# Two-layer LSTM SAGE aggregation followed by normalisation and a relational graph convolution

A Trainium2 kernel in raw Bass, and a series of changes to it. Each change is traced through the code, then its result is given.

For each of two layers the kernel runs an LSTM over the 33 neighbour positions of 512 nodes, then adds the SAGE linear terms, and a relational graph convolution follows. A step's input comes from rows of `x` turned on `pe`, from a one-hot product on `pe`, or from rows of a projected `gate_table` that `pool` gathers from DRAM into five rotating sets of `rows` slots. `pe` accumulates gates in the PSUM tensors `gates` and `work` from fp16 high and low parts, `act` evaluates the nonlinearities, and `dve` updates cell and hidden state. The engines run separate instruction streams and are ordered by counted semaphores such as `gates1`, `projected`, `table_taken` and `xg_hi_ready`.

## The inputs

The reference program's inputs, by name, type and shape:

~~~text
x: float32 [512, 128]
src: int32 [16896]
dst: int32 [16896]
edge_type_3: int32 [16896]
edge_weight: float32 [16896]
L0_gnn_conv1_wih: float32 [512, 128]
L0_gnn_conv1_whh: float32 [512, 128]
L0_gnn_conv1_bih: float32 [512]
L0_gnn_conv1_bhh: float32 [512]
L0_gnn_conv1_wl: float32 [128, 128]
L0_gnn_conv1_bl: float32 [128]
L0_gnn_conv1_wr: float32 [128, 128]
L0_gnn_conv2_wih: float32 [512, 128]
L0_gnn_conv2_whh: float32 [512, 128]
L0_gnn_conv2_bih: float32 [512]
L0_gnn_conv2_bhh: float32 [512]
L0_gnn_conv2_wl: float32 [128, 128]
L0_gnn_conv2_bl: float32 [128]
L0_gnn_conv2_wr: float32 [128, 128]
L1_gnn_weight: float32 [3, 128, 128]
~~~

## The kernel

This version passes the check below. Parts that the changes do not touch are left out, as marked.

~~~python
from contextlib import ExitStack
import numpy as np
import concourse.bass as bass
from concourse import mybir
F32 = mybir.dt.float32
F16 = mybir.dt.float16
I32 = mybir.dt.int32
ACT = mybir.ActivationFunctionType
ALU = mybir.AluOpType
P = 128
H_SCALE = 2.0 ** 8
W_SCALE = 2.0 ** 7
G_SCALE = H_SCALE * W_SCALE
X_SCALE = 2.0 ** 4
WX_SCALE = G_SCALE / X_SCALE
EPS = 1e-5
LO = 32
WARM = 18
STEPS = 33
MODES = ("XXP" + "GGGP" * 6 + "G" * 6, "PPP" + "GGGP" * 6 + "G" * 6)
GATE_I, GATE_F, GATE_G, GATE_O = range(4)
BANKS = ((GATE_I, GATE_F), (GATE_G, GATE_O))
def build_program(nc, x, src, rel, turned_x, direct_rows, step_columns, src_cols, rel_cols, dst_cols, norm_cols,
                  bias_columns, bias_rows, turned_wih, turned_whh, turned_lin, bl, rgcn_w, out):
    N, C = x.shape
    E = src.shape[0]
    T = E // N
    NR = rgcn_w.shape[0]
    K = N // P
    G = 4 * C
    HN = N // 2
    DEEP, XDEEP = 5, 2
    def steps_of(modes):
        return [(l, t) for l in range(2) for t in range(T) if MODES[l][t] in modes]
# ... lines 35 to 37 left out
    PICKED = sorted({t for _, t in by_pick}, key=lambda t: (t < 2, t))
    tabled = [l for l in range(2) if "G" in MODES[l]]
    SLOTS = DEEP * K if by_rows else 12
    def of_x(l, t):
        return MODES[l][t] in "XP"
    def x_turn(l, t):
        return from_x.index((l, t))
    def x_slot(l, t, k):
        return by_x.index((l, t)) % XDEEP * K + k
    def x_fills(l, t):
        return by_x.index((l, t)) // XDEEP + 1
    def row_slot(l, t, k):
        return by_rows.index((l, t)) % DEEP * K + k
    def row_fills(l, t):
        return by_rows.index((l, t)) // DEEP + 1
    TILES = E // P
    NM = 12
    GR = NM // 2
    BLOCKS = TILES // NM + 1
    SIZES = (GR,) + (NM,) * (BLOCKS - 2) + (TILES - GR - NM * (BLOCKS - 2),)
    ENDS = ((0, GR),) + ((0, GR, NM),) * (BLOCKS - 2) + ((0, 4, 6),)
    PE_TILES = (6, 5, 4, 5, 4, 5, 4, 5, 4, 5, 5, 4)
    NPE, NG = max(PE_TILES), max(size - by_pe for size, by_pe in zip(SIZES, PE_TILES))
    FIRST = tuple(sum(SIZES[:c]) for c in range(BLOCKS))
    PE_FIRST = tuple(sum(PE_TILES[:c]) for c in range(BLOCKS + 1))
    PT = PE_FIRST[BLOCKS]
    GT = TILES - PT
    PICK_BLOCKS = (0, 5, 9, BLOCKS)
    PICK_PIECES = (3, 4, 1)
    AHEAD = 4
    UNDER_WAY, EDGES_UNDER_WAY = 3, 2
    assert C == P and len(PE_TILES) == BLOCKS and N == G and NM <= SLOTS and T == STEPS
    assert MODES[1][:2] == "PP" and MODES[0][:2] == "XX" and 2 in PICKED
    gate_table = [nc.dram_tensor(f"gate_table{l}", (N, G), F32, kind="Internal").ap() for l in range(2)]
    msg_table = nc.dram_tensor("msg_table", (N, NR * C), F32, kind="Internal").ap()
    msg_rows = msg_table.rearrange("n (r c) -> (n r) c", c=C)
    code_table = nc.dram_tensor("code_table", (PT, P), F16, kind="Internal").ap()
    with ExitStack() as ctx:
        early, recurrent_only = ctx.enter_context(ExitStack()), ctx.enter_context(ExitStack())
        def sb_early(name, shape, dt):
            return early.enter_context(nc.sbuf_tensor(name, shape, dt))
        def sb_recurrent(name, shape, dt):
            return recurrent_only.enter_context(nc.sbuf_tensor(name, shape, dt))
        def sb(name, shape, dt):
            return ctx.enter_context(nc.sbuf_tensor(name, shape, dt))
        def sem(name):
            return ctx.enter_context(nc.semaphore(name))
        def pair(name):
            return [sem(f"{name}_{h}") for h in range(2)]
        gates = ctx.enter_context(nc.psum_tensor("gates", [P, 2, 2, 2 * HN], F32))
        work = ctx.enter_context(nc.psum_tensor("work", [P, 4, 512], F32))
        gate_bank = [gates[:, b // 2, b % 2, :] for b in range(4)]
        table_bank = [[gate_bank[2], gate_bank[3], work[:, 2, :], work[:, 3, :]],
                      [gate_bank[0], gate_bank[1], gate_bank[2], work[:, 2, :]]]
        row_bank = [work[:, 0, :], work[:, 1, :]]
        sage_bank = [work[:, 2, 0:HN], work[:, 1, 0:HN]]
        x_bank = [gate_bank[3][:, 0:HN], work[:, 3, 0:HN]]
        pick_pair = {(1, 1): (gate_bank[3], work[:, 3, :])}
        sum_bank = [work[:, b, 0:HN] for b in (3, 2)]
        o_bank = [work[:, b, 0:HN] for b in (2, 3)]
        turned_bank = [work[:, b, 0:HN] for b in (1, 0)]
        whhT = [sb_early(f"whhT{l}", [P, G], F32) for l in range(2)]
        lin_in = sb_early("lin_in", [P, 4, C], F32)
        src_direct = sb_early("src_direct", [P, len(PICKED), N], I32)
        bias_in = sb_early("bias_in", [2, 2, G], F32)
        early.close()
        pick_onehot = [sb("pick_onehot0", [P, K, PE_FIRST[PICK_BLOCKS[1]] * P], F16)]
        msg_hi = sb("msg_hi", [P, AHEAD, GR, C], F16)
        wih_hi = [sb_recurrent(f"wih_hi{l}", [P, G], F16) for l in (1, 0)][::-1]
        wih_lo = [sb_recurrent(f"wih_lo{l}", [P, G], F16) for l in range(2)]
        src_onehot = sb_recurrent("src_onehot", [P, len(PICKED), K, N], F16)
        x_hi = sb_recurrent("x_hi", [P, K, C], F16)
        x_lo = sb_recurrent("x_lo", [P, K, C], F16)
# ... lines 111 to 166 left out
        whh_hi = [sb(f"whh_hi{l}", [P, G], F16) for l in range(2)]
        whh_lo = [sb(f"whh_lo{l}", [P, G], F16) for l in range(2)]
        linT = sb("linT", [P, 4, C], F32)
        rows = sb("rows", [P, SLOTS, G], F32)
        table_sb = rows[:, 0:K, :]
        h_full = sb("h_full", [P, 2, HN], F32)
        h_hi = sb("h_hi", [P, 2, HN], F16)
        h_lo = sb("h_lo", [P, 2, HN], F16)
        h1T = sb("h1T", [P, N], F32)
        pause = sb("pause", [P, 256], F32)
        stats = sb("stats", [P, K, 6], F32)
        mean_var = sb("mean_var", [P, K, 2], F32)
        eps_col = sb("eps_col", [P, 1], F32)
        std = sb("std", [P, K], F32)
        rstd = sb("rstd", [P, K], F32)
        rgcn_hi = sb("rgcn_hi", [P, NR * C], F16)
        rgcn_lo = sb("rgcn_lo", [P, NR * C], F16)
        dst_onehot = [rows[:, s // 2, s % 2 * (G // 2):(s % 2 + 1) * (G // 2)].bitcast(F16) for s in range(2 * NM)]
        code = sb("code", [P, PT * P], F16)
# ... lines 186 to 194 left out
        bl_loaded = sem("bl_loaded")
        rgcn_loaded = sem("rgcn_loaded")
        nodes_loaded = sem("nodes_loaded")
        edges_loaded = sem("edges_loaded")
        code_computed = sem("code_computed")
        code_stored = sem("code_stored")
        code_loaded = sem("code_loaded")
        ident_ready = sem("ident_ready")
        eps_ready = sem("eps_ready")
        paused = sem("paused")
        iota_ready = sem("iota_ready")
        edge_ready = sem("edge_ready")
        bias_zeroed = sem("bias_zeroed")
        bias_ready = sem("bias_ready")
        src_rows_loaded = pair("src_rows_loaded")
        onehot_built = sem("onehot_built")
        src_first_loaded = sem("src_first_loaded")
        rows_turned = sem("rows_turned")
        x_hi_ready = sem("x_hi_ready")
        x_lo_ready = sem("x_lo_ready")
        wih_hi_ready = sem("wih_hi_ready")
        wih_lo_ready = sem("wih_lo_ready")
        x_turned = sem("x_turned")
        x_gathered = [sem(f"x_gathered_{part}") for part in ("hi", "lo")]
        xg_hi_ready = sem("xg_hi_ready")
        xg_lo_ready = sem("xg_lo_ready")
# ... lines 221 to 223 left out
        warm_ready = sem("warm_ready")
        projected = sem("projected")
        table_taken = pair("table_taken")
        table_stored = sem("table_stored")
# ... lines 228 to 275 left out
        def tiles_of(c):
            return [(True, n) for n in range(PE_TILES[c])] + [(False, n) for n in range(SIZES[c] - PE_TILES[c])]
        def pool_first(c):
            return FIRST[c] - PE_FIRST[c]
        def edge_column(c, m):
            by_pe, n = tiles_of(c)[m]
            column = PE_FIRST[c] + n if by_pe else PT + pool_first(c) + n
            return slice(column, column + 1)
        def slot_fills(c, n):
            return sum(SIZES[b] - PE_TILES[b] > n for b in range(c % 2, c + 1, 2))
        def pick_region(c):
            region = sum(c >= b for b in PICK_BLOCKS[1:])
            return region, PE_FIRST[c] - PE_FIRST[PICK_BLOCKS[region]]
        def pick_parts(c):
            half = (PE_TILES[c] + 1) // 2
            return (0, half), (half, PE_TILES[c])
        product_bank = [gate_bank[0], gate_bank[1], work[:, 0, :], work[:, 2, :], work[:, 3, :], gate_bank[2]]
        def product_banks(c):
            return product_bank if c + 1 < BLOCKS else [*product_bank[:3], gate_bank[2]]
        def relation(c, n, r):
            return product_banks(c)[n][:, r * C:(r + 1) * C]
        def groups():
            return [(k, *group) for k, group in enumerate((c, first, end) for c, ends in enumerate(ENDS)
                                                          for first, end in zip(ends, ends[1:]))]
        def apart(t):
            return 3 <= t < T - 1
# ... lines 302 to 306 left out
        def steps_apart(l, t):
            return sum(apart(u) for u in range(T)) * l + sum(apart(u) for u in range(t + 1))
        def table_owner(k):
            return 0 if k in (0, 3) else 1
        def picked_to(l, t, part):
            return pick_pair.get((l, t), (work[:, 0, :], work[:, 1, :]))[part]
        def landing(l, t, k):
            turn = fetched.index((l, t))
            return landed[turn % DEEP * K + k], 16 * (turn // DEEP + 1)
        def steps_done(l, t):
            return l * T + t + 1
        def store_half(engine, h):
            engine.wait_ge(result_ready, 2 * (h + 1))
            engine.dma_start(out[h * HN:(h + 1) * HN, :].rearrange("(k p) c -> p k c", p=P),
                             result[:, 2 * h:2 * (h + 1), :]).then_inc(result_stored, 16)
        block = ctx.enter_context(nc.Block())
        @block.sync
        def _(sp):
            def store_chunk(l, k):
                sp.wait_ge(table_taken[table_owner(k)], tabled.index(l) * (K // 2) + k // 2 + 1)
                sp.dma_start(gate_table[l][k * P:(k + 1) * P, :], table_sb[:, k, :]).then_inc(table_stored, 16)
            def load_rows(wanted, part):
                sp.dma_start(src_direct[:, wanted, :].rearrange("p e n -> p (e n)"),
                             direct_rows[wanted, :].rearrange("e n -> (e n)").partition_broadcast(P)
                             ).then_inc(src_rows_loaded[part], 16)
# ... lines 332 to 338 left out
            if 0 in tabled:
                for k in range(K):
                    store_chunk(0, k)
                sp.wait_ge(table_stored, 16 * K)
            else:
                sp.wait_ge(rows_turned, 4)
# ... lines 345 to 374 left out
        def _(pool):
            pool.memset(ident[:, :], 0.0).then_inc(ident_ready, 1)
            pool.wait_ge(ident_ready, 1)
            pool.affine_select(out=ident[:, :], in_=ident[:, :], compare_op=ALU.not_equal, fill=1.0, base=0,
                               pattern=[[-1, P]], channel_multiplier=1).then_inc(ident_ready, 1)
            pool.iota(node_iota_i[:, :], pattern=[[1, N]], base=0, channel_multiplier=0).then_inc(iota_ready, 1)
            pool.iota(block_iota_i[:, :], pattern=[[P, K]], base=0, channel_multiplier=1).then_inc(iota_ready, 1)
            pool.wait_ge(iota_ready, 2)
            pool.tensor_copy(block_iota[:, :], block_iota_i[:, :]).then_inc(iota_ready, 1)
            pool.memset(eps_col[:, :], EPS).then_inc(eps_ready, 1)
            pool.wait_ge(src_first_loaded, 16)
            issued = [(l, t, k) for l, t in fetched for k in range(K)]
            for l, t in fetched:
                if (l, t) == (0, 2):
                    pool.wait_ge(src_loaded, 16)
                by_x_row = MODES[l][t] == "X"
                if by_x_row:
                    turn = by_x.index((l, t))
                    if turn >= XDEEP:
                        pool.wait_ge(rows_turned, 2 * (turn - XDEEP + 1))
                else:
                    turn = by_rows.index((l, t))
                    if turn == 0 or by_rows[turn - 1][0] != l:
                        pool.wait_ge(table_stored, 16 * K * (tabled.index(l) + 1))
                    if turn >= DEEP:
                        pool.wait_ge(gates1[1], steps_done(*by_rows[turn - DEEP]))
                for k in range(K):
                    at = issued.index((l, t, k))
                    if at >= UNDER_WAY:
                        pool.wait_ge(*landing(*issued[at - UNDER_WAY]))
                    target, table = ((x_rows[:, x_slot(l, t, k), :], x) if by_x_row
                                     else (rows[:, row_slot(l, t, k), :], gate_table[l]))
                    if at > 0:
                        pool.memset(pause[:, :], 0.0).then_inc(paused, 1)
                        pool.wait_ge(paused, at)
                    pool.indirect_dma_start(target, None, table, bass.IndirectOffsetOnAxis(src_steps[:, t, k:k + 1], axis=0)
                                            ).then_inc(landing(l, t, k)[0], 16)
            pool.wait_ge(edge_ready, 2)
            pool.wait_ge(msg_stored, 16 * K)
            asked = [(c, n) for c in range(BLOCKS) for n in range(SIZES[c] - PE_TILES[c])]
            for c in range(BLOCKS):
                for n in range(SIZES[c] - PE_TILES[c]):
                    if c >= 3:
                        pool.wait_ge(rows_taken, pool_first(c - 2) + min(n + 1, SIZES[c - 2] - PE_TILES[c - 2]))
                    if pool_first(c) + n >= EDGES_UNDER_WAY:
                        landed, tile = asked[pool_first(c) + n - EDGES_UNDER_WAY]
                        pool.wait_ge(edge_rows_in[landed % 2][tile], 16 * slot_fills(landed, tile))
                    pool.indirect_dma_start(
                        edge_rows[:, c % 2, n, :], None, msg_rows,
                        bass.IndirectOffsetOnAxis(msg_index[:, pool_first(c) + n:pool_first(c) + n + 1], axis=0)
                        ).then_inc(edge_rows_in[c % 2][n], 16)
        @block.scalar
        def _(act):
# ... lines 428 to 432 left out
            def high_of_wih(l):
                act.wait_ge(wih_loaded[l], 16)
                act.activation(wih_hi[l][:, :], wihT[l][:, :], ACT.Copy, scale=WX_SCALE).then_inc(wih_hi_ready, 1)
            def high_of_x(half, nodes):
                act.activation(x_hi[:, half, :].rearrange("p k c -> p (k c)"), nodes, ACT.Copy, scale=X_SCALE
                               ).then_inc(x_hi_ready, 1)
            def take_x(l, t):
                i = x_turn(l, t)
                if MODES[l][t] == "X":
                    act.wait_ge(rows_turned, 2 * (by_x.index((l, t)) + 1))
                    act.activation(xg_hi[:, i % 2, :], row_bank[i % 2], ACT.Copy, scale=X_SCALE).then_inc(xg_hi_ready, 2)
                else:
                    act.wait_ge(x_gathered[0], by_pick.index((l, t)) + 1)
                    act.activation(xg_hi[:, i % 2, :], picked_to(l, t, 0), ACT.Copy).then_inc(xg_hi_ready, 2)
            def take_half(h):
                act.wait_ge(rows_turned, h + 1)
                act.activation(xg_hi[:, 0, h * HN:(h + 1) * HN], row_bank[h][:, 0:HN], ACT.Copy,
                               scale=X_SCALE).then_inc(xg_hi_ready, 1)
            def table_part(l, k):
                act.wait_ge(projected, tabled.index(l) * K + k + 1)
                act.activation(table_sb[:, k, :], table_bank[l][k], ACT.Copy, scale=G_SCALE).then_inc(table_taken[0], 1)
            high_of_wih(0)
            if 0 in tabled:
# ... lines 456 to 463 left out
            def tanh_of_cell(h, counted):
                act.wait_ge(c_ready[h], counted)
                act.activation(tanh_c[:, h, :], cell[:, h, :], ACT.Tanh).then_inc(tanh_ready[h], 1)
            def high_of_h(h, counted):
                act.wait_ge(h_full_ready[h], counted)
                act.activation(h_hi[:, h, :], h_full[:, h, :], ACT.Copy).then_inc(h_hi_ready[h], 1)
            def gates_i_f(h, counted):
                act.wait_ge(gates0[h], counted)
                act.activation(act_if[:, h, :], gates[:, h, 0, :], ACT.Sigmoid, scale=1 / G_SCALE).then_inc(if_ready[h], 1)
# ... lines 473 to 478 left out
            def gate_g(h, counted, bias):
                act.wait_ge(gates1[h], counted)
                act.activation(act_g[:, h, :], gates[:, h, 1, 0:HN], ACT.Tanh, scale=1 / G_SCALE, bias=bias
                               ).then_inc(g_ready[h], 1)
            def gate_o(l, t, h, bias):
                if apart(t):
                    act.wait_ge(gates_o[h], steps_apart(l, t))
                act.activation(act_o[:, h, :], gate_place(t, h, GATE_O), ACT.Sigmoid, scale=1 / G_SCALE, bias=bias
                               ).then_inc(o_ready[h], 1)
            act.wait_ge(cols_ready, 1)
            for l in range(2):
                for t in range(T):
# ... lines 491 to 512 left out
                    if t == 0:
# ... lines 514 to 521 left out
                        gate_o(l, t, 1, bias_o[1])
                    else:
                        i_f(1)
                        gate_g(1, now, bias_g[1])
                        tanh_of_cell(0, now)
                        gate_o(l, t, 1, bias_o[1])
                        if t + 1 < T:
                            high_of_h(0, now)
                    tanh_of_cell(1, now)
                    if l == 0 and t == 0:
                        take_x(0, 1)
                def sage_relu(h):
                    act.wait_ge(sage_done, h + 1)
                    act.activation(h1T[:, h * HN:(h + 1) * HN], sage_bank[h], ACT.Relu,
                                   bias=bl1_col[:, :]).then_inc(h1T_ready, 1)
                if l == 0:
                    act.wait_ge(bl_loaded, 48)
                    sage_relu(0)
                    sage_relu(1)
                    for h in range(2):
                        act.wait_ge(x_turned, h + 1)
                        high_of_x(slice(2 * h, 2 * h + 2), x_bank[h])
                    if 1 in tabled:
                        if 0 in tabled:
                            act.wait_ge(table_stored, 16 * K)
                        table_part(1, 0)
                        table_part(1, 3)
                    take_x(1, 0)
                    take_x(1, 1)
            act.preload_act_table(ACT.Sqrt)
            act.wait_ge(tanh_ready[1], 2 * T)
            act.wait_ge(turned_sum_done, 1)
            act.activation(yT[:, 0:HN], turned_bank[0], ACT.Copy).then_inc(yT_ready[0], 1)
            def norm_std(counted):
                act.wait_ge(ln, counted)
                act.activation(std[:, :], mean_var[:, :, 1], ACT.Sqrt, bias=eps_col[:, :]).then_inc(ln_std, 1)
            act.wait_ge(eps_ready, 1)
            norm_std(2 * K)
            def take_table(k):
                act.wait_ge(msg_projected, k + 1)
                act.activation(table2_sb[:, k, :], gate_bank[k][:, 0:NR * C], ACT.Copy, scale=rstd[:, k:k + 1]
                               ).then_inc(msg_taken[0], 1)
            def high_of_x2(half):
# ... lines 565 to 581 left out
            for k, c, first, end in groups():
# ... lines 583 to 599 left out
                if not last_by_pe:
                    act.wait_ge(rows_taken, pool_first(c) + last + 1)
                if first == 0:
                    act.wait_ge(relations_added, PE_FIRST[c + 1])
                act.activation(msg_hi[:, k % AHEAD, 0:end - first, :], msg_full[:, k % 2, 0:end - first, :], ACT.Copy).then_inc(msg_hi_ready, 1)
                if c == 0:
                    take_picked(1)
            act.wait_ge(msg_free, len(groups()))
            for h in range(2):
                act.activation(aggT[:, h * HN:(h + 1) * HN], work[:, 1, h * HN:(h + 1) * HN], ACT.Relu
# ... lines 610 to 616 left out
        def _(dve):
            def high_of_whh(l):
                dve.wait_ge(whh_loaded[l], 16)
                dve.tensor_scalar(whh_hi[l][:, :], whhT[l][:, :], W_SCALE, None,
                                  op0=ALU.mult).then_inc(whh_hi_ready, 1)
            def low_of_wih(l):
                dve.wait_ge(wih_hi_ready, l + 1)
                dve.scalar_tensor_tensor(wih_lo[l][:, :], wihT[l][:, :], WX_SCALE, wih_hi[l][:, :],
                                         op0=ALU.mult, op1=ALU.subtract).then_inc(wih_lo_ready, 1)
            def low_of_x(half, nodes, counted):
                dve.wait_ge(x_hi_ready, counted)
                dve.scalar_tensor_tensor(x_lo[:, half, :].rearrange("p k c -> p (k c)"), nodes, X_SCALE,
                                         x_hi[:, half, :].rearrange("p k c -> p (k c)"),
                                         op0=ALU.mult, op1=ALU.subtract).then_inc(x_lo_ready, 1)
            def low_of_whh(l):
                dve.wait_ge(whh_hi_ready, l + 1)
                dve.scalar_tensor_tensor(whh_lo[l][:, :], whhT[l][:, :], W_SCALE, whh_hi[l][:, :],
                                         op0=ALU.mult, op1=ALU.subtract).then_inc(whh_lo_ready, 1)
            def take_x(l, t):
                i = x_turn(l, t)
                if MODES[l][t] == "X":
                    dve.wait_ge(xg_hi_ready, 2 * (i + 1))
                    dve.scalar_tensor_tensor(xg_lo[:, i % 2, :], row_bank[i % 2], X_SCALE, xg_hi[:, i % 2, :],
                                             op0=ALU.mult, op1=ALU.subtract).then_inc(xg_lo_ready, 2)
                else:
                    dve.wait_ge(x_gathered[1], by_pick.index((l, t)) + 1)
                    dve.tensor_copy(xg_lo[:, i % 2, :], picked_to(l, t, 1)).then_inc(xg_lo_ready, 2)
            def take_half(h):
# ... lines 645 to 648 left out
            def build_onehot(e, blocks):
                dve.wait_ge(iota_ready, 3)
                dve.wait_ge(src_rows_loaded[min(e, 1)], 16)
                for b in blocks:
                    ins = dve.tensor_scalar(src_onehot[:, e, b, :], src_direct[:, e, :], block_iota[:, b:b + 1], None,
                                            op0=ALU.is_equal)
                    if b == K - 1:
                        ins.then_inc(onehot_built, 1)
# ... lines 657 to 660 left out
            def low_of_bias(l):
                dve.wait_ge(bias_ready, 2 * tabled.index(l) + 1)
                dve.tensor_tensor(bias_parts[LO:LO + 2, l, :], bias_in[:, l, :], bias_parts[0:2, l, :],
                                  ALU.subtract).then_inc(bias_ready, 1)
# ... lines 665 to 672 left out
            low_of_wih(0)
            def table_part(l, k):
                dve.wait_ge(projected, tabled.index(l) * K + k + 1)
                dve.tensor_scalar(table_sb[:, k, :], table_bank[l][k], G_SCALE, None, op0=ALU.mult).then_inc(table_taken[1], 1)
            dve.wait_ge(cols_loaded, 16)
            dve.tensor_tensor(bias_cols[:, :, :], bias_in_cols[:, :, 0, :], bias_in_cols[:, :, 1, :], ALU.add
# ... lines 679 to 693 left out
            def centre_weights():
                dve.wait_ge(mean_ready, 1)
                dve.tensor_tensor(rgcn_centred[:, :], rgcn_sb[:, :, :].rearrange("p r c -> p (r c)"),
                                  work[:, 0, 0:NR * C], ALU.subtract).then_inc(centred_ready, 1)
            def new_h(h, counted):
                dve.wait_ge(tanh_ready[h], counted)
# ... lines 700 to 711 left out
            def first_cell(h):
                dve.wait_ge(g_ready[h], l * T + 1)
                dve.tensor_tensor(cell[:, h, :], act_if[:, h, 0:HN], act_g[:, h, :], ALU.mult).then_inc(c_ready[h], 1)
            def build_picks(blocks):
                if l == 1:
                    for b in blocks:
                        build_pick(0, b)
# ... lines 719 to 725 left out
                dve.wait_ge(ig_ready[h], step)
                dve.tensor_tensor(cell[:, h, :], prod_ig[:, h, :], prod_fc[:, h, :], ALU.add
                                  ).then_inc(c_ready[h], 1)
            def before_steps(l):
                if l == 1:
                    centre_weights()
                    for h in range(2):
                        dve.wait_ge(x_hi_ready, h + 2)
                        low_of_x(slice(2 * h, 2 * h + 2), x_bank[h], 2 + h)
                    if 1 in tabled:
                        if 0 in tabled:
                            dve.wait_ge(table_stored, 16 * K)
                        table_part(1, 1)
                        table_part(1, 2)
                    take_x(1, 0)
                    take_x(1, 1)
                    dve.wait_ge(code_loaded, 16 * BLOCKS)
            def beside_first_layer(t):
                if t == 4:
                    dve.tensor_copy(node_iota[:, :], node_iota_i[:, :])
                elif t == 5:
                    dve.wait_ge(edges_loaded, 96)
                    dve.tensor_copy(code_tiles[:, :], src_tiles[:, :]).then_inc(code_computed, 1)
                elif t == 6:
                    dve.tensor_copy(dst_f[:, :], dst_edges[:, :]).then_inc(edge_ready, 1)
                elif t == 7:
                    dve.scalar_tensor_tensor(msg_index[:, :], src_edges[:, :], float(NR), rel_edges[:, :],
                                             op0=ALU.mult, op1=ALU.add).then_inc(edge_ready, 1)
                elif t == 10:
                    if 1 in tabled:
                        high_of_bias(1)
                elif t == 11:
                    if 1 in tabled:
                        low_of_bias(1)
                elif t == 18:
                    dve.wait_ge(bl_loaded, 48)
                    dve.wait_ge(x_loaded, 16)
                    dve.tensor_scalar(xT_biased[:, :], xT[:, :], bl2_col[:, :], None, op0=ALU.add
                                      ).then_inc(residual_ready, 1)
                elif t in (19, 20, 22, 32):
                    dve.wait_ge(nodes_loaded, 16)
                    k = (19, 20, 22, 32).index(t)
                    dve.tensor_tensor(x_nodes[:, k, :], x_nodes[:, k, :], bl2_rows[:, :], ALU.add
                                      ).then_inc(residual_ready, 1)
                elif t == 12:
                    high_of_whh(1)
                elif t == 13:
                    low_of_whh(1)
                elif t == 21:
                    low_of_wih(1)
                elif t == 23:
                    dve.tensor_scalar(norm_scaled[:, :], norm_edges[:, 0:PT], 1 / (X_SCALE * W_SCALE), None, op0=ALU.mult
                                      ).then_inc(scales_ready, 1)
                elif 24 <= t < 24 + NR:
                    dve.wait_ge(scales_ready, 1)
                    dve.scalar_tensor_tensor(pick_scale[:, t - 24, :], rel_picked[:, :], float(t - 24), norm_scaled[:, :],
                                             op0=ALU.is_equal, op1=ALU.mult).then_inc(scales_ready, 1)
# ... lines 783 to 787 left out
            for l in range(2):
                before_steps(l)
                build_picks(range(0, 6))
                first_cell(0)
                new_h(0, l * T + 1)
                low_of_h(0, l * (T - 1) + 1)
                first_cell(1)
                high_of_h(1, l * T + 1)
                new_h(1, l * T + 1)
                if l == 0:
                    take_x(0, 1)
                    build_onehot(0, range(2, K))
                for t in range(1, T):
                    now, step = l * T + t + 1, l * (T - 1) + t
                    spare = [s for s in range(8, T) if s != 12]
                    if l == 1 and t in spare[:K * PICK_PIECES[1]]:
                        build_pick(1, spare.index(t))
                    if l == 0:
                        beside_first_layer(t)
                    low_of_h(1, step)
                    if t + 1 < T and of_x(l, t + 1):
                        take_x(l, t + 1)
                    if l == 0 and (t in onehot_blocks):
                        build_onehot(*onehot_blocks[t])
                    if l == 1 and 4 <= t < 8:
                        build_picks(range(t + 4, t + 5))
                    elif l == 1 and t == 1:
                        build_picks(range(6, 8))
                    elif l == 1 and t == 12:
# ... lines 817 to 829 left out
            def link(ins):
                steps[0] += 1
                ins.then_inc(ln, 1)
            def count_stats(chunks):
                for k in chunks:
                    link(dve.bn_stats(stats[:, k, :], summed(k)))
# ... lines 836 to 843 left out
            def summed(k):
                return sum_bank[k // 2][:, k % 2 * P:(k % 2 + 1) * P]
# ... lines 846 to 887 left out
            def relations_of(c):
                return ([(0, 1)] + [add for n in range(1, PE_TILES[c]) for add in ((n, 1), (n - 1, 2))]
                        + [(PE_TILES[c] - 1, 2)])
# ... lines 891 to 924 left out
        def _(pe):
            def add_bias(l, k, first=False, last=False):
                return pe.matmul(table_bank[l][k], ones16[:, :], bias_parts[:, l, :], start=first, stop=last,
                                 skip_group_check=True)
            def project(l, inT, k, first=False, last=False):
                return pe.matmul(table_bank[l][k], inT[:, k * P:(k + 1) * P], wihT[l][:, :], start=first, stop=last,
                                 skip_group_check=True)
            def keep_warm(bank, n):
                for _ in range(n):
                    pe.matmul(bank, zeros16[:, 0:P], zeros16[:, :], start=True, stop=True)
            pe.wait_ge(warm_ready, 1)
            keep_warm(work[:, 0, :], WARM)
            def gather_x(l, t):
                e = PICKED.index(t)
                pe.wait_ge(onehot_built, e + 1)
                for part, x_part in enumerate((x_hi, x_lo)):
                    for k in range(K):
                        pe.wait_ge((x_hi_ready, x_lo_ready)[part], 1 if l == 0 else 2 + k // 2)
                        mm = pe.matmul(picked_to(l, t, part), x_part[:, k, :], src_onehot[:, e, k, :], start=(k == 0),
                                       stop=(k == K - 1), skip_group_check=True)
                    mm.then_inc(x_gathered[part], 1)
            def turn_rows(l, t):
                bank = row_bank[x_turn(l, t) % 2]
                for k in range(K):
                    pe.wait_ge(*landing(l, t, k))
                    to = row_bank[k // 2][:, k % 2 * P:(k % 2 + 1) * P] if (l, t) == (0, 0) else bank[:, k * P:(k + 1) * P]
                    mm = pe.transpose(to, x_rows[:, x_slot(l, t, k), :], ident[:, :])
                    if k % 2 == 1:
                        mm.then_inc(rows_turned, 1)
            def opens_bank(t, gate):
                return gate in (GATE_I, GATE_G) or (gate == GATE_O and apart(t))
            def gathered_part(l, t, h, wanted, last=False, opens=True):
                i = x_turn(l, t)
                for gate in wanted:
                    for n, (w, x_part) in enumerate(((wih_hi, xg_hi), (wih_lo, xg_hi), (wih_hi, xg_lo))):
                        mm = pe.matmul(gate_place(t, h, gate), w[l][:, gate * P:(gate + 1) * P],
                                       x_part[:, i % 2, h * HN:(h + 1) * HN], start=(opens and opens_bank(t, gate) and n == 0),
                                       stop=(last and gate == wanted[-1] and n == 2), skip_group_check=True)
                return mm
            def gathered_taken(l, t):
                pe.wait_ge(xg_hi_ready, 2 * (x_turn(l, t) + 1))
                pe.wait_ge(xg_lo_ready, 2 * (x_turn(l, t) + 1))
            def first_gates(l):
                for h in range(2):
                    if l == 0:
                        pe.wait_ge(xg_lo_ready, h + 1)
                        if 0 in tabled:
                            pe.wait_ge(table_taken[0], K // 2)
                            pe.wait_ge(table_taken[1], K // 2)
                    else:
                        if 1 in tabled:
                            pe.wait_ge(table_taken[0], len(tabled) * K // 2)
                            pe.wait_ge(table_taken[1], len(tabled) * K // 2)
                        gathered_taken(1, h)
                    gathered_part(l, 0, h, (GATE_I,), True).then_inc(gates0[h], 1)
                    gathered_part(l, 0, h, BANKS[1], True).then_inc(gates1[h], 1)
            pe.wait_ge(wih_loaded[0], 16)
            if 0 in tabled:
                pe.wait_ge(x_loaded, 16)
                pe.wait_ge(bias_ready, 2)
                for k in range(K):
                    add_bias(0, k, first=True)
                    project(0, xT, k, last=True).then_inc(projected, 1)
            pe.wait_ge(ident_ready, 2)
            turn_rows(0, 0)
# ... lines 990 to 995 left out
            for l in range(2):
                hi, lo = whh_hi[l], whh_lo[l]
                def input_part(t, h, wanted):
                    for gate in wanted:
                        for k in range(2):
                            pe.matmul(gate_place(t, h, gate)[:, k * P:(k + 1) * P],
                                      rows[:, row_slot(l, t, 2 * h + k), gate * P:(gate + 1) * P], ident[:, :], is_transpose=True,
                                      start=(opens_bank(t, gate) and k == 0), stop=False, skip_group_check=True)
                def products(t, h, wanted, weights, state, last=False, opens=False):
                    for gate in wanted:
                        for n, w in enumerate(weights):
# ... lines 1007 to 1027 left out
                def picked_second(t, h):
                    pe.wait_ge(g_ready[h], l * T + t)
                    pe.wait_ge(o_ready[h], l * T + t)
                    gathered_part(l, t, h, BANKS[1])
                def gathered_first(t, h):
# ... lines 1033 to 1036 left out
                def gathered_second(t, h):
                    before = l * T + t
                    pe.wait_ge(g_ready[h], before)
                    if apart(t) and apart(t - 1):
                        input_part(t, h, (GATE_G,))
                        pe.wait_ge(o_ready[h], before)
                        input_part(t, h, (GATE_O,))
                    else:
                        pe.wait_ge(o_ready[h], before)
                        input_part(t, h, BANKS[1])
                for t in range(1, T):
                    input_first, input_second = ((picked_first, picked_second) if of_x(l, t)
                                                 else (gathered_first, gathered_second))
                    input_first(t, 0)
                    input_second(t, 0)
                    if t + 1 < T and MODES[l][t + 1] == "X":
                        turn_rows(l, t + 1)
                    elif t + 1 < T and MODES[l][t + 1] == "P":
                        gather_x(l, t + 1)
                    input_first(t, 1)
                    if not of_x(l, t):
                        input_second(t, 1)
                    recurrent(t, 0, l * (T - 1) + t)
                    if of_x(l, t):
                        input_second(t, 1)
                    recurrent(t, 1, l * (T - 1) + t)
                def linear_turned(h):
                    pe.matmul(turned_bank[h], linT[:, 3, :], h1T[:, h * HN:(h + 1) * HN], start=(h == 1), stop=False,
                              skip_group_check=True)
                def sage_node_major(h):
# ... lines 1067 to 1071 left out
                def sage_turned_sum(h):
                    pe.matmul(turned_bank[h], linT[:, 2, :], h_full[:, h, :], start=False, stop=True,
                              skip_group_check=True).then_inc(turned_sum_done, 1)
# ... lines 1075 to 1078 left out
                if l == 0:
                    pe.wait_ge(whh_hi_ready, 2)
                    pe.wait_ge(whh_lo_ready, 2)
                    if 1 in tabled:
                        pe.wait_ge(bias_ready, 2 * len(tabled))
                    pe.wait_ge(wih_loaded[1], 16)
                    pe.wait_ge(wih_hi_ready, 2)
                    pe.wait_ge(wih_lo_ready, 2)
                    pe.wait_ge(rgcn_loaded, 16)
                    pe.wait_ge(o_ready[0], T)
                    pe.matmul(work[:, 0, 0:NR * C], mean_of_rows[:, :], rgcn_sb[:, :, :].rearrange("p r c -> p (r c)"),
                              start=True, stop=True).then_inc(mean_ready, 1)
# ... lines 1091 to 1096 left out
                    def turn_x(h):
                        for n in range(2):
                            k = 2 * h + n
                            mm = pe.transpose(x_bank[h][:, n * P:(n + 1) * P], h1T[:, k * P:(k + 1) * P], ident[:, :])
                        mm.then_inc(x_turned, 1)
                    sage_turned(1)
                    pe.wait_ge(h1T_ready, 1)
                    turn_x(0)
                    pe.wait_ge(h1T_ready, 2)
                    turn_x(1)
                    if 1 in tabled:
                        pe.wait_ge(o_ready[1], T)
                        for k in range(K):
                            add_bias(1, k, first=True)
                            project(1, h1T, k, last=True).then_inc(projected, 1)
                    pe.wait_ge(centred_ready, 1)
                    gather_x(1, 0)
                    gather_x(1, 1)
                    first_gates(1)
                else:
                    for k in range(K):
                        pe.matmul(sum_bank[k // 2][:, k % 2 * P:(k % 2 + 1) * P], h1T[:, k * P:(k + 1) * P],
                                  linT[:, 3, :], start=(k % 2 == 0), stop=False, skip_group_check=True)
                    pe.wait_ge(residual_ready, K + 1)
                    pe.matmul(turned_bank[0], ident[:, :], xT_biased[:, 0:HN], start=True, stop=False, skip_group_check=True)
                    for k in range(K):
                        pe.matmul(sum_bank[k // 2][:, k % 2 * P:(k % 2 + 1) * P], ident[:, :], x_nodes[:, k, :],
                                  start=False, stop=False, skip_group_check=True)
# ... lines 1125 to 1135 left out
            def pick_bank(c, h, part):
                return work[:, 2 * h + part, :] if c == 0 else gates[:, h, part, :]
# ... lines 1138 to 1157 left out
            def multiply(c):
                for n in range(PE_TILES[c]):
                    if n in (0, pick_parts(c)[1][0]):
                        pe.wait_ge(picked_taken, 2 * c + (1 if n == 0 else 2))
                    if n == 0 and c >= 1:
                        pe.wait_ge(relations_added, PE_FIRST[c])
# ... lines 1164 to 1205 left out
_LSTM = ["wih", "whh", "bih", "bhh", "wl", "bl", "wr"]
_INS = (["x", "src", "dst", "edge_type_3", "edge_weight"]
# ... lines 1208 to 1224 left out
def kernel(**inputs):
# ... lines 1226 to 1229 left out
    for name in _INS:
        a = np.ascontiguousarray(inputs[name])
        arrays[f"in_{name}"] = a
        aps[name] = nc.dram_tensor(f"in_{name}", a.shape, mybir.dt.from_np(a.dtype), kind="ExternalInput").ap()
    out = nc.dram_tensor("out", inputs["x"].shape, F32, kind="ExternalOutput").ap()
    laid = lay_out(arrays)
    for name, a in laid.items():
        arrays[name] = a
        aps[name] = nc.dram_tensor(name, a.shape, mybir.dt.from_np(a.dtype), kind="ExternalInput").ap()
# ... lines 1239 to 1247 left out
~~~

## The check

Each version is built for the chip and then run in the instruction-level simulator with its race detector on. The run must end, and the outputs must be finite and agree with the reference within bounds. A version can fail by a data race (a PSUM bank conflict among them), a semaphore race, a deadlock, NaN or inf, wrong values, a read of memory that it has not written, or a refusal by the build. The simulator fills memory that was never written with NaN and refuses most reads of bytes that still belong to an earlier tile.

## Change 1, to the kernel above

~~~diff
--- before.py
+++ after.py
@@ -173,7 +173,6 @@
         h_hi = sb("h_hi", [P, 2, HN], F16)
         h_lo = sb("h_lo", [P, 2, HN], F16)
         h1T = sb("h1T", [P, N], F32)
-        pause = sb("pause", [P, 256], F32)
         stats = sb("stats", [P, K, 6], F32)
         mean_var = sb("mean_var", [P, K, 2], F32)
         eps_col = sb("eps_col", [P, 1], F32)
@@ -201,13 +200,14 @@
         code_loaded = sem("code_loaded")
         ident_ready = sem("ident_ready")
         eps_ready = sem("eps_ready")
-        paused = sem("paused")
         iota_ready = sem("iota_ready")
         edge_ready = sem("edge_ready")
         bias_zeroed = sem("bias_zeroed")
         bias_ready = sem("bias_ready")
         src_rows_loaded = pair("src_rows_loaded")
         onehot_built = sem("onehot_built")
+        h1_rows_ready = sem("h1_rows_ready")
+        h1_stored = sem("h1_stored")
         src_first_loaded = sem("src_first_loaded")
         rows_turned = sem("rows_turned")
         x_hi_ready = sem("x_hi_ready")
@@ -404,9 +404,6 @@
                         pool.wait_ge(*landing(*issued[at - UNDER_WAY]))
                     target, table = ((x_rows[:, x_slot(l, t, k), :], x) if by_x_row
                                      else (rows[:, row_slot(l, t, k), :], gate_table[l]))
-                    if at > 0:
-                        pool.memset(pause[:, :], 0.0).then_inc(paused, 1)
-                        pool.wait_ge(paused, at)
                     pool.indirect_dma_start(target, None, table, bass.IndirectOffsetOnAxis(src_steps[:, t, k:k + 1], axis=0)
                                             ).then_inc(landing(l, t, k)[0], 16)
             pool.wait_ge(edge_ready, 2)
~~~

The change drops the `pause` buffer, the `paused` semaphore and the memset and wait before each row gather but the first on `pool`, and declares two semaphores, `h1_rows_ready` and `h1_stored`. Two things are to be checked: whether the remaining waits order every `pool.indirect_dma_start` after the last read of its `x_rows` or `rows` slot, and whether the buffers allocated after `pause` share no live bytes at their new addresses.

`MODES` has `X` only at (0, 0) and (0, 1), so an `X` turn stays below `XDEEP` = 2 and the eight gathers from `x` fill eight `x_rows` slots once each. The 48 `G` steps rotate over `DEEP` = 5 sets of `rows` slots. Turn 0 awaits `table_stored` at 64, since `table_sb` is `rows[:, 0:K, :]`. From turn 5, `pool.wait_ge(gates1[1], steps_done(*by_rows[turn - DEEP]))` awaits the count that `gate_g` uses for that step. `pe` issues `input_second(t, 1)` before `recurrent(t, 1)`, and the Trainium skill, page "TensorE: Matmul & The Clock Gate", states that matmuls complete in program order, so the slot's reads are over. `paused` was raised and awaited by `pool` alone and ordered no other engine.

`pause` held 1024 bytes per partition between `h1T` and `stats`. From `stats` through `code` the calls keep order and size, with no stack closed between them. They move down together, stay disjoint, and begin in bytes that `pool` was zeroing before its gathers for both layers, where no recurrent buffer held live data.

Verdict: it passes the check.

Result: the version passed the check.

## Change 2, to the kernel above

~~~diff
--- before.py
+++ after.py
@@ -88,11 +88,11 @@
         work = ctx.enter_context(nc.psum_tensor("work", [P, 4, 512], F32))
         gate_bank = [gates[:, b // 2, b % 2, :] for b in range(4)]
         table_bank = [[gate_bank[2], gate_bank[3], work[:, 2, :], work[:, 3, :]],
-                      [gate_bank[0], gate_bank[1], gate_bank[2], work[:, 2, :]]]
+                      [work[:, 2, :], work[:, 3, :], work[:, 0, :], work[:, 1, :]]]
         row_bank = [work[:, 0, :], work[:, 1, :]]
         sage_bank = [work[:, 2, 0:HN], work[:, 1, 0:HN]]
         x_bank = [gate_bank[3][:, 0:HN], work[:, 3, 0:HN]]
-        pick_pair = {(1, 1): (gate_bank[3], work[:, 3, :])}
+        pick_pair = {(1, 1): (work[:, 2, :], work[:, 3, :])}
         sum_bank = [work[:, b, 0:HN] for b in (3, 2)]
         o_bank = [work[:, b, 0:HN] for b in (2, 3)]
         turned_bank = [work[:, b, 0:HN] for b in (1, 0)]
@@ -404,9 +404,9 @@
                         pool.wait_ge(*landing(*issued[at - UNDER_WAY]))
                     target, table = ((x_rows[:, x_slot(l, t, k), :], x) if by_x_row
                                      else (rows[:, row_slot(l, t, k), :], gate_table[l]))
-                    if at > 0:
+                    if not by_x_row:
                         pool.memset(pause[:, :], 0.0).then_inc(paused, 1)
-                        pool.wait_ge(paused, at)
+                        pool.wait_ge(paused, by_rows.index((l, t)) * K + k + 1)
                     pool.indirect_dma_start(target, None, table, bass.IndirectOffsetOnAxis(src_steps[:, t, k:k + 1], axis=0)
                                             ).then_inc(landing(l, t, k)[0], 16)
             pool.wait_ge(edge_ready, 2)
@@ -530,6 +530,9 @@
                     tanh_of_cell(1, now)
                     if l == 0 and t == 0:
                         take_x(0, 1)
+                    elif t == 0:
+                        table_part(1, 3)
+                        take_x(1, 1)
                 def sage_relu(h):
                     act.wait_ge(sage_done, h + 1)
                     act.activation(h1T[:, h * HN:(h + 1) * HN], sage_bank[h], ACT.Relu,
@@ -541,13 +544,9 @@
                     for h in range(2):
                         act.wait_ge(x_turned, h + 1)
                         high_of_x(slice(2 * h, 2 * h + 2), x_bank[h])
-                    if 1 in tabled:
-                        if 0 in tabled:
-                            act.wait_ge(table_stored, 16 * K)
-                        table_part(1, 0)
-                        table_part(1, 3)
                     take_x(1, 0)
-                    take_x(1, 1)
+                    act.wait_ge(table_stored, 16 * K)
+                    table_part(1, 0)
             act.preload_act_table(ACT.Sqrt)
             act.wait_ge(tanh_ready[1], 2 * T)
             act.wait_ge(turned_sum_done, 1)
@@ -732,13 +731,9 @@
                     for h in range(2):
                         dve.wait_ge(x_hi_ready, h + 2)
                         low_of_x(slice(2 * h, 2 * h + 2), x_bank[h], 2 + h)
-                    if 1 in tabled:
-                        if 0 in tabled:
-                            dve.wait_ge(table_stored, 16 * K)
-                        table_part(1, 1)
-                        table_part(1, 2)
                     take_x(1, 0)
-                    take_x(1, 1)
+                    dve.wait_ge(table_stored, 16 * K)
+                    table_part(1, 1)
                     dve.wait_ge(code_loaded, 16 * BLOCKS)
             def beside_first_layer(t):
                 if t == 4:
@@ -797,6 +792,9 @@
                 if l == 0:
                     take_x(0, 1)
                     build_onehot(0, range(2, K))
+                else:
+                    table_part(1, 2)
+                    take_x(1, 1)
                 for t in range(1, T):
                     now, step = l * T + t + 1, l * (T - 1) + t
                     spare = [s for s in range(8, T) if s != 12]
@@ -971,11 +969,8 @@
                         if 0 in tabled:
                             pe.wait_ge(table_taken[0], K // 2)
                             pe.wait_ge(table_taken[1], K // 2)
-                    else:
-                        if 1 in tabled:
-                            pe.wait_ge(table_taken[0], len(tabled) * K // 2)
-                            pe.wait_ge(table_taken[1], len(tabled) * K // 2)
-                        gathered_taken(1, h)
+                    elif h == 0:
+                        gathered_taken(1, 0)
                     gathered_part(l, 0, h, (GATE_I,), True).then_inc(gates0[h], 1)
                     gathered_part(l, 0, h, BANKS[1], True).then_inc(gates1[h], 1)
             pe.wait_ge(wih_loaded[0], 16)
@@ -1052,6 +1047,9 @@
                     if t + 1 < T and MODES[l][t + 1] == "X":
                         turn_rows(l, t + 1)
                     elif t + 1 < T and MODES[l][t + 1] == "P":
+                        if (l, t) == (1, 1):
+                            pe.wait_ge(table_taken[0], K)
+                            pe.wait_ge(table_taken[1], K)
                         gather_x(l, t + 1)
                     input_first(t, 1)
                     if not of_x(l, t):
@@ -1104,15 +1102,19 @@
                     turn_x(0)
                     pe.wait_ge(h1T_ready, 2)
                     turn_x(1)
-                    if 1 in tabled:
-                        pe.wait_ge(o_ready[1], T)
-                        for k in range(K):
-                            add_bias(1, k, first=True)
-                            project(1, h1T, k, last=True).then_inc(projected, 1)
                     pe.wait_ge(centred_ready, 1)
                     gather_x(1, 0)
+                    pe.wait_ge(o_ready[1], T)
+                    for k in (0, 1):
+                        add_bias(1, k, first=True)
+                        project(1, h1T, k, last=True).then_inc(projected, 1)
+                    first_gates(1)
+                    for k in (2, 3):
+                        add_bias(1, k, first=True)
+                        project(1, h1T, k, last=True).then_inc(projected, 1)
+                    pe.wait_ge(table_taken[0], K // 2 + 1)
+                    pe.wait_ge(table_taken[1], K // 2 + 1)
                     gather_x(1, 1)
-                    first_gates(1)
                 else:
                     for k in range(K):
                         pe.matmul(sum_bank[k // 2][:, k % 2 * P:(k % 2 + 1) * P], h1T[:, k * P:(k + 1) * P],
~~~

The change moves the layer-1 table projections and the (1, 1) pick into `work`, splits them around `first_gates(1)`, and keeps the pause only for `gate_table` gathers. Two things are to be checked: whether every new write to a `work` bank waits for the last read of its earlier contents, and whether the reordered waits on `projected`, `table_taken` and `xg_hi_ready` can all be met.

`gather_x(1, 0)` fills banks 0 and 1 of `work` after `centred_ready`, raised by the `dve` read of bank 0, and `h1T_ready` at 2, raised once `act` has read both `sage_bank` entries, banks 2 and 1. Projection 0 may therefore enter bank 2. Projection 1 enters bank 3, where `x_bank[1]` lay; `gather_x(1, 0)` already awaited `x_hi_ready` and `x_lo_ready` at 3. Projections 2 and 3 reuse banks 0 and 1 after `gathered_taken(1, 0)`, so both `take_x(1, 0)` reads are done. `gather_x(1, 1)` awaits 3 on each `table_taken`: two layer-0 parts, then the reads of banks 2 and 3. `gather_x(1, 2)` awaits 4, the reads of banks 0 and 1.

On `act` and `dve`, `take_x(1, 0)` needs only `gather_x(1, 0)`, and it releases `first_gates(1)`. `table_part(1, 0)` and `table_part(1, 1)` need `projected` at 5 and 6, both issued earlier. The parts for 7 and 8 follow step 0's gates, and `pe` projects them without awaiting that step. `paused` rises once per `gate_table` gather, matching its wait. Every wait is reachable.

Verdict: it passes the check.

Result: the version passed the check.

## Change 3, on top of change 2

~~~diff
--- before.py
+++ after.py
@@ -530,9 +530,6 @@
                     tanh_of_cell(1, now)
                     if l == 0 and t == 0:
                         take_x(0, 1)
-                    elif t == 0:
-                        table_part(1, 3)
-                        take_x(1, 1)
                 def sage_relu(h):
                     act.wait_ge(sage_done, h + 1)
                     act.activation(h1T[:, h * HN:(h + 1) * HN], sage_bank[h], ACT.Relu,
@@ -544,9 +541,13 @@
                     for h in range(2):
                         act.wait_ge(x_turned, h + 1)
                         high_of_x(slice(2 * h, 2 * h + 2), x_bank[h])
+                    if 1 in tabled:
+                        if 0 in tabled:
+                            act.wait_ge(table_stored, 16 * K)
+                        table_part(1, 0)
+                        table_part(1, 3)
                     take_x(1, 0)
-                    act.wait_ge(table_stored, 16 * K)
-                    table_part(1, 0)
+                    take_x(1, 1)
             act.preload_act_table(ACT.Sqrt)
             act.wait_ge(tanh_ready[1], 2 * T)
             act.wait_ge(turned_sum_done, 1)
~~~

The change makes `act` run `table_part(1, 0)`, `table_part(1, 3)`, `take_x(1, 0)` and `take_x(1, 1)` in that order before the layer-1 steps. Two things are to be checked: whether `table_taken[0]` reaches `K // 2 + 1` only once `work[:, 2, :]` has been read, and whether `projected` can reach the count that `table_part(1, 3)` awaits before `act` has run `take_x(1, 0)`.

In layer 0, `act` takes the table parts k = 0 and 3, which leaves `table_taken[0]` at `K // 2` = 2. Its next increment belongs to `table_part(1, 0)`, which reads `table_bank[1][0]`, that is `work[:, 2, :]`, and raises the count to 3. The wait of `pe` for `K // 2 + 1` therefore still stands for a finished read of that bank, and this place holds.

`table_part(1, 3)` awaits `projected` at `tabled.index(l) * K + k + 1` = 4 + 3 + 1 = 8. Layer 0 left 4, and `for k in (0, 1):` on `pe` adds two, making 6. `pe` then enters `first_gates(1)`, which stands before `for k in (2, 3):`. There `gathered_taken(1, 0)` awaits `xg_hi_ready` at `2 * (x_turn(l, t) + 1)`. Layer 0 has nine steps in `X` or `P`, so the turn is 9 and the target 20, while layer 0 left 18.

The missing 2 come from `take_x(1, 0)` on `act`, which now stands behind `table_part(1, 3)`. So `act` waits for projections 2 and 3, `pe` cannot issue them before `first_gates(1)` passes, and `first_gates(1)` waits for `act`: the circle is closed.

Verdict: it deadlocks.

Result: the version deadlocked.

~~~text
DeadlockException: Deadlock detected!
simulate(): machine quiescent with 13 timeline(s) still parked — deadlock:
  Core 0: ACT waits for PE, PE waits for ACT.
  Core 0: ACT is stuck at I-2391 (Activation, kernel.py:453): projected (Sem142) is 6 and must be >= 8. PE I-7819 (Matmult, kernel.py:929) would add 1, but comes 20 instructions after I-7799, where PE is stuck; 1 more instruction would add to it.
  Core 0: PE is stuck at I-7799 (EventSemaphore, just before kernel.py:959): xg_hi_ready (Sem136) is 18 and must be >= 20. ACT I-2393 (Activation, kernel.py:446) would add 2, but comes 2 instructions after I-2391, where ACT is stuck; 8 more instructions would add to it.
  Core 0: PL is stuck at I-767 (EventSemaph
~~~
